# A change to a kernel

A Trainium2 kernel in Tile for eight cores. Each change is traced through the code before it is run; then its result is given, and at the end why.

## The inputs

From the reference program:

~~~python
kernel_name = 'mk_perceiver_d1_seqx_r4_b1bd10'
~~~

The reference program's inputs, by name, type and shape, before any split over the cores:

~~~text
x: bfloat16 [32, 64, 256]
ctx_1024: bfloat16 [32, 1601, 256]
L0_xattn_ws_w: bfloat16 [256, 4096]
L0_xattn_sa_wq: bfloat16 [256, 256]
L0_xattn_sa_wk: bfloat16 [256, 256]
L0_xattn_sa_wv: bfloat16 [256, 256]
L0_xattn_qa_q: bfloat16 [64, 256]
L0_xattn_qa_wk: bfloat16 [256, 256]
L0_xattn_qa_wv: bfloat16 [256, 256]
L0_xattn_mn_w: bfloat16 [64, 256]
L0_xattn_hn_w: bfloat16 [64, 256]
L0_attn_Wq: bfloat16 [256, 256]
L0_attn_bq: bfloat16 [256]
L0_attn_Wk1: bfloat16 [256, 256]
L0_attn_bk1: bfloat16 [256]
L0_attn_Wk2: bfloat16 [256, 256]
L0_attn_bk2: bfloat16 [256]
L0_attn_Wv1: bfloat16 [256, 256]
L0_attn_bv1: bfloat16 [256]
L0_attn_Wv2: bfloat16 [256, 256]
L0_attn_bv2: bfloat16 [256]
L0_attn_g1: bfloat16 [16]
L0_attn_g2: bfloat16 [16]
L0_attn_g3: bfloat16 [16]
L0_attn_g4: bfloat16 [16]
L0_attn_ln_g: bfloat16 [256]
L0_attn_ln_b: bfloat16 [256]
L0_attn_Wo: bfloat16 [256, 256]
L0_attn_bo: bfloat16 [256]
L0_ffn_router_weight: bfloat16 [8, 256]
L0_ffn_router_bias: bfloat16 [8]
L0_ffn_gate_up_proj: bfloat16 [8, 1024, 256]
L0_ffn_gate_up_proj_bias: bfloat16 [8, 1024]
L0_ffn_down_proj: bfloat16 [8, 256, 512]
L0_ffn_down_proj_bias: bfloat16 [8, 256]
~~~

## The kernel

This version passes the check below. Parts that the changes do not touch are left out, as marked.

~~~python
import math
from contextlib import ExitStack
import concourse.bass as bass
import concourse.tile as tile
from concourse import mybir
BF = mybir.dt.bfloat16
F32 = mybir.dt.float32
AF = mybir.ActivationFunctionType
OP = mybir.AluOpType
AX = mybir.AxisListType
ALL8 = ("core_a", "core_b", "hbm")
GROUPS = [list(range(8))]
PRE = "L0_attn_"
def input_shard_spec():
    spec = {
        "x": (ALL8, None, None),
        "ctx_1024": (ALL8, None, None),
        "L0_xattn_ws_w": (None, ALL8),
        "L0_ffn_gate_up_proj": (ALL8, None, None),
        "L0_ffn_down_proj": (ALL8, None, None),
    }
    for w in ("Wq", "Wk1", "Wv1", "Wk2", "Wv2", "Wo"):
        spec[PRE + w] = (ALL8, None)
    return spec
class Pinned:
    def __init__(self, tc, eng):
        self.tc, self.eng, self.on = tc, eng, True
    def __getattr__(self, name):
        f = getattr(self.eng, name)
        def call(*a, **k):
            r = f(*a, **k)
            return self.tc.keep_in_program_order(r) if self.on and hasattr(r, "ins") else r
        return call
class Lane:
    def __init__(self, tc, eng):
        self.tc, self.eng, self.prev = tc, eng, None
    def __getattr__(self, name):
        f = getattr(self.eng, name)
        def call(*a, **k):
            r = f(*a, **k)
            if hasattr(r, "ins"):
                if self.prev is not None:
                    dep = mybir.DependencyInfo(mybir.DependencyClass.NoSync, mybir.DependencyReason.DATA)
                    self.tc.add_manual_dep(r.ins, self.prev.name, dep, reason="lane")
                self.prev = r.ins
            return r
        return call
class Op:
    def __init__(self, eng, cost, reads=(), w=None, al=None, fr=None, serial=True, favor=0.0, slack=0.0):
        self.eng, self.cost, self.reads, self.w = eng, cost, reads, w
        self.al, self.fr, self.serial = al, fr, serial
        self.slot = None
        self.favor, self.slack = favor, slack
class Sched:
    HOP = 0.16
    SAME = {"P": 0.0, "V": 0.12, "A": 0.12, "G": 0.1, "-": 0.0}
    def __init__(self, now, rings):
        self.free = dict.fromkeys("PVAG", now)
        self.done = {}
        self.now = now
        self.ring = rings
        self.ref = []
    def at(self, label, t):
        self.done[label] = (t, "-")
    def when(self, st, op):
        best = None
        for e, c in zip(op.eng, op.cost if isinstance(op.cost, tuple) else (op.cost,) * len(op.eng)):
# ... lines 68 to 89 left out
        for st in live:
# ... lines 91 to 105 left out
    def drive(self, *streams):
        live = []
        for g, pen in streams:
            kind = pen if isinstance(pen, str) else ""
            st = {"g": g, "pen": 0.0 if kind else pen, "last": None, "op": None, "n": 0, "lead": kind == "lead", "follow": kind == "follow"}
            st["op"] = next(g, None)
            if st["op"] is not None:
                live.append(st)
        while live:
            pick = None
            for st in live:
                b = self.when(st, st["op"])
                if b is None:
                    continue
                key = b[0] + st["pen"]
                if st["pen"] > 0.0 and b[2] != "-":
                    key += self.hold(live, b)
                if pick is None or key < pick[0]:
                    pick = (key, st, b)
            assert pick is not None, [(s["op"].eng, s["op"].reads, s["op"].al) for s in live]
            _, st, (t, c, e) = pick
            op = st["op"]
            end = t + c
            if e != "-":
                self.free[e] = end
            st["last"] = (end, e)
            st["n"] += 1
            if st["lead"]:
                self.ref.append((e, c))
            if op.w is not None:
                self.done[op.w] = (end, e)
            if op.al:
                op.slot = (op.al, self.ring[op.al][0])
                self.ring[op.al][0] += 1
            op.eng = e
            if op.fr:
                self.ring[op.fr[0]][1][op.fr[1]] = end
            try:
                st["op"] = st["g"].send(op)
            except StopIteration:
                live.remove(st)
def kernel(tc, ins, outs):
    nc = tc.nc
    out = outs[0]
    G, SP = nc.gpsimd, nc.sync
    PE, V, A = Pinned(tc, nc.tensor), Pinned(tc, nc.vector), Pinned(tc, nc.scalar)
    GP = Pinned(tc, nc.gpsimd)
    LP, LV, LA = Lane(tc, nc.tensor), Lane(tc, nc.vector), Lane(tc, nc.scalar)
    NE = 3072
    O_DN = 2048
    NW = 1024
    NA = 384
    CH = ((0, 104), (104, 97))
    with (
        tc.tile_pool(name="const", bufs=1) as cp,
        tc.tile_pool(name="work", bufs=2) as wp,
        tc.tile_pool(name="ps", bufs=2, space=bass.MemoryType.PSUM) as pm,
        tc.tile_pool(name="chain", bufs=2, space=bass.MemoryType.PSUM) as pc,
        tc.tile_pool(name="pacc", bufs=2, space=bass.MemoryType.PSUM) as pa,
        tc.tile_pool(name="tp", bufs=2, space=bass.MemoryType.PSUM) as pt_,
    ):
        def T(shape, dt, name):
            return cp.tile(shape, dt, name=name)
        ph1 = ExitStack()
        p1 = ph1.enter_context(tc.tile_pool(name="ph1", bufs=1))
        early = ExitStack()
        ep = early.enter_context(tc.tile_pool(name="early", bufs=1))
        def T1(shape, dt, name):
            return p1.tile(shape, dt, name=name)
        def TE(shape, dt, name):
            return ep.tile(shape, dt, name=name)
        def mmps(name):
            return pm.tile([128, 512], F32, name=name, tag="mm")
        def chps(t, name):
            return pc.tile([128, 512], F32, name=name, tag="ch") if t else pt_.tile([128, 512], F32, name=name, tag="tp")
        def chtp(t, name):
            return pc.tile([128, 1024], BF, name=name, tag="ch") if t else pt_.tile([128, 1024], BF, name=name, tag="tp")
        def accps(name):
            return pa.tile([128, 512], F32, name=name, tag="acc")
        def tpps(name):
            return pt_.tile([128, 1024], BF, name=name, tag="tp")
        A.preload_act_table_set("exp_and_others")
        wz = cp.tile([128, 512], BF, name="wz")
        V.memset(wz[:], 0.0)
        wps = [None]
        def warm(n):
            if wps[0] is None:
                wps[0] = accps("warm")
            for _ in range(n):
                PE.matmul(wps[0][:], wz[:, 0:128], wz[:], start=True, stop=True)
# ... lines 196 to 203 left out
        def ld_ctx(eng, b):
            eng.dma_start(ctxn0[:, b, :], ctx[b, 0:832, :].rearrange("(n r) d -> n (r d)", r=8))
            eng.dma_start(ctxn1[0:96, b, :], ctx[b, 832:1600, :].rearrange("(n r) d -> n (r d)", r=8))
# ... lines 207 to 213 left out
        NB = 1024 + 256 + 8
        brow = T([128, NB], BF, "brow")
# ... lines 216 to 227 left out
        GP.affine_select(out=ident[:], in_=ident[:], compare_op=OP.is_equal, fill=0.0, base=0, pattern=[[-1, 128]], channel_multiplier=1)
# ... lines 229 to 251 left out
        CT = T1([128, 16, 4, 202], BF, "CT")
        e0 = T([128, 128], BF, "e0")
        bones = T([128, 128], F32, "bones")
        Pp = [T([128, 202], BF, "Pp%d" % t) for t in range(2)]
        mhalf = T([128, 1], F32, "mhalf")
# ... lines 257 to 261 left out
        def early_consts():
            V.memset(CT[:, 2:16, :, 200:201], 0.0)
            V.memset(bones[:], 0.0)
            for h in range(2):
                V.memset(bones[64 * h:64 * h + 64, 64 * h:64 * h + 64], 1.0 / 64)
            for t in range(2):
                V.memset(Pp[t][:], 0.0)
            V.memset(mhalf[:], -0.5)
        evn = [0]
        def evac(dst, src):
            evn[0] += 1
            if evn[0] % 2:
                V.tensor_copy(dst, src)
            else:
                A.copy(dst, src)
# ... lines 277 to 291 left out
        es = T1([128, NE], BF, "es")
        gall = T1([128, 8, 256], BF, "gall")
        w2all = T1([128, 8, NW], BF, "w2all")
        wat = T([128, 8, NA], BF, "wat")
        wall = T([128, 8, NE], BF, "wall")
        bc = ExitStack()
        cc = bc.enter_context(tc.collective(replica_groups=GROUPS, shared_outs=[gall[:], w2all[:], wat[:], wall[:]], sems=4))
        def bcast(i, dst, src):
            inc = cc.remote_dma_broadcast_einops(dst[:], src, remote_sem=cc.sems[i], repeat="R p f -> S p R f")
            if True:
                tc.keep_in_program_order(cc.last_trigger)
            return lambda: cc.wait_inc(cc.sems[i], inc, acquire=[dst[:]])
        warm(2)
        p = mmps("p_g")
# ... lines 306 to 314 left out
        GP.affine_select(out=E16[:], in_=E16[:], compare_op=OP.is_ge, fill=0.0, base=0, pattern=[[1, 256]], channel_multiplier=-16)
        GP.affine_select(out=E16[:], in_=E16[:], compare_op=OP.is_ge, fill=0.0, base=15, pattern=[[-1, 256]], channel_multiplier=16)
# ... lines 317 to 330 left out
        def prep_wa():
            p = tpps("p_wa")
            pv = p[:, 0:384].rearrange("p (c w i) -> p c w i", c=2, w=6)
            for ch in range(2):
                PE.transpose(p[:, 192 * ch:192 * ch + 128], wa[:, 128 * ch:128 * ch + 128], ident[:])
                PE.transpose(p[:, 192 * ch + 128:192 * ch + 192], wb[:, 128 * ch:128 * ch + 128], ident[0:64, 0:64])
            esw = was[:].rearrange("p (c w i) -> p c w i", c=2, w=6)
            V.tensor_tensor(out=esw[:, :, 0:5, :], in0=pv[:, :, 0:5, :], in1=idl[:].unsqueeze(2).to_broadcast([128, 2, 5, 32]), op=OP.add)
            V.tensor_copy(esw[:, :, 5, :], pv[:, :, 5, :])
            return bcast(2, wat, was[:])
        waits = []
        def prep_expert():
# ... lines 343 to 353 left out
            evac(es[:, O_DN:O_DN + 1024], p[:])
            waits.append(bcast(3, wall, es[:]))
        def ctx_T(b, ks=(4, 8, 12, 0)):
            for k0 in ks:
# ... lines 358 to 360 left out
                for kk in range(4):
                    k = k0 + kk
                    L = 97 if k < 2 else 96
# ... lines 364 to 370 left out
        def w2tile(k, ab):
            return 4 * ab + k // 4, k % 4
        PT = [T([104, 2, 2, 2, 64], BF, "PT%d" % t) for t in range(2)]
        def scores(t, sc, ks=range(16)):
            for k in ks:
                for ab in range(2):
                    R, ft = w2tile(k, ab)
                    for j in range(2):
                        PE.matmul(sc[64 * j:64 * j + 64, 0:200], gall[:, R, ft * 64:ft * 64 + 64],
                                  CT[:, k, 2 * t + j, ab:ab + 200], start=(k == START[t] and ab == 0), stop=(k == STOP[t] and ab == 1))
        START, STOP = (4, 4), (3, 3)
        def softmax(t, sc):
            mx = wp.tile([128, 1], F32, name="mx")
            V.tensor_reduce(out=mx[:], in_=sc[:, 0:200], axis=AX.X, op=OP.max)
            nb = wp.tile([128, 1], F32, name="nb")
            V.tensor_scalar(out=nb[:], in0=mx[:], scalar1=-1.0 / 16, scalar2=None, op0=OP.mult)
            pe = wp.tile([128, 200], F32, name="pe", bufs=1)
            sm = wp.tile([128, 1], F32, name="sm")
            yield
            A.activation(pe[:], sc[:, 0:200], AF.Exp, bias=nb[:], scale=1.0 / 16, accum_out=sm[:])
            yield
            V.reciprocal(sm[:], sm[:])
            V.tensor_scalar(out=Pp[t][:, 1:201], in0=pe[:], scalar1=sm[:], scalar2=None, op0=OP.mult)
        def probs_T(t):
            p = tpps("p_pt")
            for c, (m0, L) in enumerate(CH):
                for ab in range(2):
                    PE.transpose(p[0:L, (2 * c + ab) * 128:(2 * c + ab + 1) * 128], Pp[t][:, m0 + 1 - ab:m0 + 1 - ab + L], ident[:])
            for c, (m0, L) in enumerate(CH):
                for j in range(2):
                    V.tensor_copy(PT[t][0:L, c, j, :, :], p[0:L, 256 * c:256 * c + 256].rearrange("p (a j q) -> p j a q", a=2, j=2)[:, j])
        xln = T([128, 2, 256], F32, "xln")
        def rsig(dst, src, eps):
            l = wp.tile([128, 1], F32, name="lnt", bufs=6)
            V.tensor_scalar(out=l[:], in0=src, scalar1=eps, scalar2=None, op0=OP.add)
            G.tensor_tensor(out=dst, in0=l[:], in1=mhalf[:], op=OP.pow)
        def lnorm(dst, src):
            st = wp.tile([128, 6], F32, name="st", bufs=4)
            V.bn_stats(out=st[:], in_=src)
            mv = wp.tile([128, 2], F32, name="mv", bufs=4)
            V.bn_aggr(out=mv[:], in_=st[:])
            rs = wp.tile([128, 1], F32, name="rs", bufs=4)
            rsig(rs[:], mv[:, 1:2], 1e-05)
            V.tensor_scalar(out=dst, in0=src, scalar1=mv[:, 0:1], scalar2=rs[:], op0=OP.subtract, op1=OP.mult)
        x1 = T([128, 2, 256], F32, "x1")
        VA = {"V": V, "A": A}
        def cpy(e):
            return V.tensor_copy if e == "V" else A.copy
        mem, memi, PWT, pws = {}, {}, {}, {}
        def mem_pe(t):
            for g in range(10):
                if g < 8:
                    o_ = yield Op("P", 0.268, reads=(("PT", t), ("ev", t, g - 4)) if g >= 4 else (("PT", t),), al="mm", serial=False)
                    if g == 0:
                        pwp[0] = pwp[0] or ph1.enter_context(tc.tile_pool(name="pwp", bufs=8, reuse_waits="tile"))
                    p = mmps("pw")
                    pws[t, g] = (p, o_.slot)
                    for kk in range(2):
                        if kk:
                            yield Op("P", 0.268, w=("pw", t, g))
                        k = 2 * g + kk
                        for j in range(2):
                            b = 2 * t + j
                            for c, (m0, L) in enumerate(CH):
                                if c == 1 and k >= 2:
                                    L = 96
                                src = ctxn0 if c == 0 else ctxn1
                                o = (2 * kk + j) * 128
                                PE.matmul(p[:, o:o + 128], src[0:L, b, 128 * k:128 * k + 128],
                                          PT[t][0:L, c, j, :, :].rearrange("p a q -> p (a q)"), start=(c == 0), stop=(c == 1))
                if g >= 2:
                    o_ = yield Op("P", 0.268, reads=(("ev", t, g - 2), "w2"), al="acc" if g == 2 else None, serial=False)
                    if g == 2:
                        if "w2" not in waited:
                            waited.add("w2")
                            wait_w2()
                        mem[t] = accps("mem")
                        memi[t] = o_.slot
                    for k in (2 * g - 4, 2 * g - 3):
                        if k % 2:
                            yield Op("P", 0.268, w=("mem", t) if g == 9 else ("fold", t, g - 2))
                        for ab in range(2):
                            R, ft = w2tile(k, ab)
                            PE.matmul(mem[t][:, 0:256], PWT[t, g - 2][:, k % 2, ab].rearrange("p j q -> p (j q)"),
                                      w2all[:, R, ft * 256:ft * 256 + 256], start=(k == 0 and ab == 0), stop=(k == 15 and ab == 1))
        def mem_ev(t):
            for g in range(8):
                prev = [("fold", 0, g) if g < 7 else ("mem", 0)] if t else []
                o_ = yield Op("A" if t else "VA", 0.54 if t else (0.68, 0.54), reads=[("pw", t, g)] + prev, w=("ev", t, g), fr=None, serial=False)
                p, slot = pws[t, g]
                PWT[t, g] = pwp[0].tile([128, 2, 2, 2, 64], BF, name="PWT")
                pv = p[:].rearrange("p (k j a q) -> p k a j q", k=2, j=2, a=2)
                for kk in range(2):
                    cpy(o_.eng)(PWT[t, g][:, kk], pv[:, kk])
                S.ring["mm"][1][slot[1]] = S.free[o_.eng]
        pwp = [None]
        waited = set()
        def ln(key, dst, src, fr=None):
            yield Op("V", 0.34)
            st = wp.tile([128, 6], F32, name="st" + key, bufs=1)
            V.bn_stats(out=st[:], in_=src)
            yield Op("V", 0.07)
            mv = wp.tile([128, 2], F32, name="mv" + key, bufs=1)
            V.bn_aggr(out=mv[:], in_=st[:])
            rs = yield from rsq(key, mv[:, 1:2], 1e-05)
            yield Op("V", 0.32, fr=fr)
            V.tensor_scalar(out=dst, in0=src, scalar1=mv[:, 0:1], scalar2=rs[:], op0=OP.subtract, op1=OP.mult)
        def rsq(key, src, eps):
            yield Op("V", 0.07)
            l = wp.tile([128, 1], F32, name="lnt" + key, bufs=1)
            V.tensor_scalar(out=l[:], in0=src, scalar1=eps, scalar2=None, op0=OP.add)
            yield Op("G", 0.51)
            r = wp.tile([128, 1], F32, name="rs" + key, bufs=1)
            GP.tensor_tensor(out=r[:], in0=l[:], in1=mhalf[:], op=OP.pow)
            return r
        def x_ln():
            yield Op("-", 0.0, reads=("xt",))
            for t in range(2):
                yield from ln("x", xln[:, t, :], xt[:, t, :])
                yield Op("A", 0.36)
                junk = wp.tile([128, 256], BF, name="junk%d" % t, bufs=1)
                A.activation(junk[:], xln[:, t, :], AF.Square, scale=1.0 / 16, accum_out=sq[:, t, 3:4])
                yield Op("V", 0.07, w=("xln", t))
                V.tensor_scalar(out=sq[:, t, 3:4], in0=sq[:, t, 3:4], scalar1=1.1920929e-07, scalar2=None, op0=OP.add)
                yield Op("G", 0.62, w=("u1", t), serial=False, reads=(("xln", t),))
                GP.tensor_tensor(out=u1[:, t, :], in0=xln[:, t, :], in1=hnw[:], op=OP.mult)
        sq = T([128, 2, 4], F32, "sq")
        sqs = T([128, 2, 4], F32, "sqs")
        u1 = T([128, 2, 256], F32, "u1")
        def post_mem(t):
            key = str(t)
            yield Op("-", 0.0, reads=(("mem", t), ("xln", t)), w=("pm", t))
            m = mem[t]
            yield Op("A", 0.36, w=("sq0", t))
            junk = wp.tile([128, 256], BF, name="junk" + key, bufs=1)
            A.activation(junk[:], m[:, 0:256], AF.Square, scale=1.0 / 16, accum_out=sq[:, t, 0:1])
            yield Op("V", 0.34, reads=(("pm", t),), w=("a", t), serial=False)
            a = wp.tile([128, 256], F32, name="h" + key, bufs=1)
            V.tensor_tensor(out=a[:], in0=m[:, 0:256], in1=mnw[:], op=OP.mult)
            av[t] = a
            yield Op("P", 0.1, reads=(("sq0", t),), w=("ms", t), serial=False)
            PE.matmul(m[:, 256:257], bones[:], sq[:, t, 0:1], start=True, stop=True)
            yield Op("V", 0.4, reads=(("a", t),), w=("sq1", t), serial=False)
            junv = wp.tile([128, 256], BF, name="xn" + key, bufs=1)
            V.scalar_tensor_tensor(out=junv[:], in0=a[:], scalar=2.0 / 256, in1=xln[:, t, :], op0=OP.mult, op1=OP.mult, accum_out=sq[:, t, 1:2])
            yield Op("-", 0.0, reads=(("ms", t),), serial=False)
            r = yield from rsq(key, m[:, 256:257], 1.1920929e-07)
            yield Op("-", 0.0, w=("r", t))
            yield Op("P", 0.1, reads=(("sq1", t), ("sq2", t)), w=("s3", t), serial=False)
            PE.matmul(m[:, 257:260], bones[:], sq[:, t, 1:4], start=True, stop=True)
            yield Op("V", 0.07, reads=(("s3", t),), w=("s3c", t), fr=memi[t], serial=False)
            V.tensor_copy(sqs[:, t, 1:4], m[:, 257:260])
            yield Op("V", 0.07, reads=(("s3c", t), ("r", t)), serial=False)
            t1 = wp.tile([128, 1], F32, name="ss" + key, bufs=2)
            V.tensor_scalar(out=t1[:], in0=sqs[:, t, 2:3], scalar1=r[:], scalar2=sqs[:, t, 1:2], op0=OP.mult, op1=OP.add)
            yield Op("V", 0.07, w=("h2", t))
            h2 = wp.tile([128, 1], F32, name="ss" + key, bufs=2)
            V.tensor_scalar(out=h2[:], in0=t1[:], scalar1=r[:], scalar2=sqs[:, t, 3:4], op0=OP.mult, op1=OP.add)
            yield Op("G", 0.51, w=("hr", t))
            hr = wp.tile([128, 1], F32, name="hr" + key, bufs=1)
            GP.tensor_tensor(out=hr[:], in0=h2[:], in1=mhalf[:], op=OP.pow)
            yield Op("V", 0.4, reads=(("u2", t), ("u1", t), ("r", t)), w=("w", t), serial=False)
            V.scalar_tensor_tensor(out=a[:], in0=u2s[t][:], scalar=r[:], in1=u1[:, t, :], op0=OP.mult, op1=OP.add)
            yield Op("V", 0.4, reads=(("hr", t),))
            V.scalar_tensor_tensor(out=x1[:, t, :], in0=a[:], scalar=hr[:], in1=xt[:, t, :], op0=OP.mult, op1=OP.add)
        pcols = T([128, 70], F32, "pcols")
        bu1 = T([128, 32], F32, "bu1")
        bg1 = T([128, 32], F32, "bg1")
        gE = T([16, 2, 256], BF, "gE")
# ... lines 540 to 547 left out
        def consts_g2():
            GP.memset(e0[:], 0.0)
            GP.memset(e0[0:1, :], 1.0)
            GP.memset(bo1[:], 0.0)
            for h in range(2):
                GP.memset(bo1[64 * h:64 * h + 64, 64 * h:64 * h + 64], 1.0)
        def consts_v():
            V.memset(o16[:], 1.0 / 64)
            V.tensor_copy(gcf[:], gcol[:])
            for i in range(2):
                V.tensor_scalar(out=gE[:, i, :], in0=E16[:], scalar1=gcf[:, 2 * i:2 * i + 1], scalar2=None, op0=OP.mult)
# ... lines 559 to 573 left out
        def consts_e(p2, p3):
            V.tensor_scalar(out=bu1[:], in0=pcols[:, 0:64].rearrange("p (e u i) -> p e u i", e=8, u=2)[:, :, 1, :],
                            scalar1=1.0, scalar2=None, op0=OP.add)
            V.tensor_scalar(out=bg1[:], in0=pcols[:, 0:64].rearrange("p (e u i) -> p e u i", e=8, u=2)[:, :, 0, :],
                            scalar1=1.702, scalar2=None, op0=OP.mult)
            V.tensor_copy(g13[:], p2[:])
            V.tensor_copy(gp[:], p3[:, 0:8].rearrange("p (a b) -> p a b", a=2))
            for ch in range(2):
                V.tensor_scalar(out=bqg[:, ch:ch + 1], in0=pcols[:, 64 + ch:65 + ch], scalar1=gp[:, ch, 3:4], scalar2=gp[:, ch, 1:2], op0=OP.mult, op1=OP.add)
            for i in range(4):
                V.tensor_scalar(out=mask4[:, 128 * i:128 * i + 128], in0=p3[:, 128:256], scalar1=1.0 / 64, scalar2=None, op0=OP.mult)
        def W(w, ch):
            o = ch * 192 + w * 32
            return wat[:, :, o:o + 32]
        wqT = T([128, 2, 256], BF, "wqT")
        def mk_wq():
            yield Op("-", 0.0, reads=("wat",))
            for ch in range(2):
                yield Op("G", 0.6, w="wq")
                GP.tensor_copy(wqT[:, ch, :].rearrange("p (r i) -> p r i", r=8), W(0, ch))
        x2 = T([128, 2, 256], F32, "x2")
        hnT = T([128, 2, 256], BF, "hnT")
        acc = T([128, 2, 256], F32, "acc")
        cw = T([128, 2, 8], F32, "cw")
        def kv_bias(t, half):
            o_ = yield Op("P", 0.27, al=CH_T[t], serial=False)
            p = chps(t, "p_kv")
            PE.matmul(p[:], e0[:], brow[:, 512 * half:512 * half + 512], start=True, stop=False)
            return p, o_.slot
        def to_T(t, src, w=None):
            o_ = yield Op("P", 0.2, al=CH_T[t], w=w)
            p = chtp(t, "p_t")
            for ch in range(2):
                PE.transpose(p[:, 128 * ch:128 * ch + 128], src[:, 128 * ch:128 * ch + 128], ident[:])
            return p, o_.slot
        CH_T = ("tp", "ch")
        kvs, sms, p12s, qTs, qgs, uvs, xnTs, av, u2s = {}, {}, {}, {}, {}, {}, {}, {}, {}
        def q_side(t):
            key = str(t)
            o_ = yield Op("P", 0.3, al="ch", reads=(("xnT", t), "wq") + ((("ps", t, 1),) if t else ()), w=("pq", t))
            qTs[t] = wp.tile([128, 2, 128], BF, name="qT" + key, bufs=1)
            qgs[t] = wp.tile([128, 2, 128], BF, name="qg" + key, bufs=1)
# ... lines 616 to 625 left out
        def p12_side(t):
            for j in range(2):
                yield Op("G", 0.62, reads=(("sm", t, j),), w=("p12", t, j))
                p12s[t, j] = wp.tile([128, 256], BF, name="p12%d" % t, bufs=2)
                GP.tensor_tensor(out=p12s[t, j][:], in0=sms[t, j][:, 0:256], in1=sms[t, j][:, 256:512], op=OP.mult)
        def uv_side(t):
            o_ = yield Op("P", 0.3, al=CH_T[t], reads=(("ps", t, 1),))
            p = chps(t, "p_uv")
            for i in range(2):
                PE.matmul(p[:, 256 * i:256 * i + 256], bo1[:], kvs[t][:, 3 - 2 * i, :], start=True, stop=True)
            yield Op("V", 0.6, fr=o_.slot, w=("uv", t))
            uvs[t] = wp.tile([128, 512], BF, name="uvk%d" % t, bufs=1)
            V.tensor_tensor(out=uvs[t][:], in0=p[:], in1=g13[:], op=OP.mult)
        def pm_side(t):
            yield Op("A", 0.36, reads=(("a", t),), w=("sq2", t))
            junk = wp.tile([128, 256], BF, name="junk%d" % t, bufs=1)
            A.activation(junk[:], av[t][:], AF.Square, scale=1.0 / 16, accum_out=sq[:, t, 2:3])
        def u2_side(t):
            o_ = yield Op("VG", (0.34, 0.62), reads=(("sq1", t),), w=("u2", t))
            u2s[t] = wp.tile([128, 256], F32, name="hw%d" % t, bufs=1)
            (V if o_.eng == "V" else GP).tensor_tensor(out=u2s[t][:], in0=av[t][:], in1=hnw[:], op=OP.mult)
        def sides(t):
            return [(f(t), 0.0) for f in (q_side, pm_side, u2_side, p12_side, uv_side)]
        def attn(t):
            key = str(t)
            C = CH_T[t]
            def tl(shape, dt, name, bufs=1):
                return wp.tile(shape, dt, name=name + key, bufs=bufs)
            xn = tl([128, 256], BF, "xn")
            yield from ln(key, xn[:], x1[:, t, :])
            p, sl = yield from to_T(t, xn, ("pxn", t))
            xnT = tl([128, 2, 128], BF, "xnT")
            xnTs[t] = xnT
            ps = [(yield from kv_bias(t, 0))]
            o_ = yield Op("VA", (0.25, 0.28), favor=0.3 if t else 0.0, fr=sl, w=("xnT", t), reads=(("pxn", t),), serial=False)
            cpy(o_.eng)(xnT[:], p[:, 0:256].rearrange("p (a b) -> p a b", a=2))
            kv = tl([128, 4, 256], BF, "kv")
            for half in range(2):
                if half:
                    ps.append((yield from kv_bias(t, 1)))
                o_ = yield Op("P", 0.53, w=("pkv", t, half), reads=(("xnT", t), "wat"), serial=False)
                p, sl = ps[half]
                for ch in range(2):
                    o = ch * 192 + (1 + 2 * half) * 32
# ... lines 670 to 691 left out
            for ch in range(2):
                for j in range(2):
                    q = slice(64 * j, 64 * j + 64)
                    PE.matmul(p[q, :].rearrange("p (i c e) -> p i c e", i=2, c=2)[:, :, ch, :], qTs[t][:, ch, q],
                              sms[t, j][:].rearrange("p (i c e) -> p i c e", i=2, c=2)[:, :, ch, :], start=True, stop=True)
            for i in range(2):
                yield Op("V", 0.33, fr=o_.slot if i else None, reads=(("po", t), ("uv", t)), w=("y", t, i), serial=False)
                uv = uvs[t]
                V.tensor_tensor(out=uv[:, 256 * i:256 * i + 256], in0=p[:, 256 * i:256 * i + 256], in1=uv[:, 256 * i:256 * i + 256], op=OP.mult)
                if i == 0:
                    sao = (yield Op("P", 0.3, al=C, reads=(("qg", t), ("p12", t, 0), ("p12", t, 1)), w=("po4", t), serial=False)).slot
                    pao = chps(t, "p_o4")
                    PE.matmul(pao[:, 0:256], wz[:, 0:128], wz[:, 0:256], start=True, stop=False)
                    for ch in range(2):
                        c = slice(128 * ch, 128 * ch + 128)
                        for j in range(2):
                            q = slice(64 * j, 64 * j + 64)
                            PE.matmul(pao[q, c], qgs[t][:, ch, q], p12s[t, j][:, c], start=False, stop=False)
            for i in range(2):
                yield Op("P", 0.135, reads=(("y", t, i), ("po4", t)), serial=False, w=("ao", t))
                PE.matmul(pao[:, 0:256], ident[:], uv[:, 256 * i:256 * i + 256], start=False, stop=(i == 1))
            n = tl([128, 256], BF, "xn")
            yield from ln(key, n[:], pao[:, 0:256], fr=sao)
            p, sl = yield from to_T(t, n)
            nT = tl([128, 2, 128], BF, "xnT")
            o_ = yield Op("VA", (0.52, 0.56), fr=sl, favor=0.3 if t else 0.0)
            for ch in range(2):
                pt, sc_, bi = p[:, 128 * ch:128 * ch + 128], pcols[:, 66 + ch:67 + ch], pcols[:, 68 + ch:69 + ch]
                if o_.eng == "V":
                    V.tensor_scalar(out=nT[:, ch, :], in0=pt, scalar1=sc_, scalar2=bi, op0=OP.mult, op1=OP.add)
                else:
                    A.activation(nT[:, ch, :], pt, AF.Identity, bias=bi, scale=sc_)
            o_ = yield Op("P", 0.45, al=C)
            p = chps(t, "p_o2")
            PE.matmul(p[:, 0:256], e0[:], brow[:, 1024:1280], start=True, stop=False)
            for ch in range(2):
                PE.matmul(p[:, 0:256], nT[:, ch, :], W(5, ch), start=False, stop=(ch == 1))
            yield Op("V", 0.34, fr=o_.slot)
            V.tensor_tensor(out=x2[:, t, :], in0=p[:, 0:256], in1=x1[:, t, :], op=OP.add)
            hn = tl([128, 256], BF, "xn")
            yield from ln(key, hn[:], x2[:, t, :])
            p, sl = yield from to_T(t, hn)
            o_ = yield Op("VA", (0.25, 0.28), favor=0.3 if t else 0.0, fr=sl, w=("hnT", t))
            cpy(o_.eng)(hnT[:, :, 128 * t:128 * t + 128], p[:, 0:256].rearrange("p (a b) -> p a b", a=2))
        def router(t):
            key = str(t)
            def tl(shape, dt, name):
                return wp.tile(shape, dt, name=name + key, bufs=1)
            o_ = yield Op("P", 0.1, al=CH_T[t])
            p = chps(t, "p_r")
            PE.matmul(p[:, 0:8], e0[:], brow[:, 1280:1288], start=True, stop=False)
            for dh in range(2):
                PE.matmul(p[:, 0:8], hnT[:, dh, 128 * t:128 * t + 128], rwT[:, dh, :], start=False, stop=(dh == 1))
            lg, m8, nm, ex, th = (tl([128, n], F32, nme) for n, nme in ((8, "lg"), (8, "m8"), (1, "nm"), (8, "ex"), (8, "th")))
            yield Op("V", 0.07, fr=o_.slot)
# ... lines 747 to 770 left out
            p = pa.tile([128, 1024], BF, name="p_c", tag="acc")
# ... lines 772 to 781 left out
        SMAX = 1.702 * 7.0 / (1.0 + math.exp(-1.702 * 7.0))
        pg, pu, fs, fu, fh, pd = {}, {}, {}, {}, {}, {}
        LAG = 3
        def ffn_pe(t):
            for e in range(8 + LAG):
                if e < 8:
                    for g, dst, al in ((0, pg, "mm"), (1, pu, "tp")):
# ... lines 789 to 792 left out
                        if "wall" not in waited:
                            waited.add("wall")
                            open_ffn()
                        p = mmps("p_gt") if g == 0 else pt_.tile([128, 512], F32, name="p_up", tag="tp")
# ... lines 797 to 813 left out
        def back(t, e, n, name):
            i = 8 * t + e - n
            return [(name, i // 8, i % 8)] if i >= 0 else []
        def ffn_gate(t):
            for e in range(8):
                for it in range(4):
                    yield Op("A", 0.25, reads=[("pg", t, e)] + back(t, e, 4, "fh"), w=("fs", t, e) if it == 3 else None, serial=False)
                    if it == 0:
                        p, slot = pg[t, e]
                        s = fp[0].tile([128, 512], BF, name="fs")
                    f = slice(128 * it, 128 * it + 128)
                    A.activation(s[:, f], p[:, f], AF.Silu, bias=bg1[:, 4 * e + it:4 * e + it + 1], scale=1.702)
                S.ring["mm"][1][slot[1]] = S.free["A"]
                fs[t, e] = s
        def ffn_upb(t):
            for e in range(8):
# ... lines 830 to 832 left out
                u = fp[0].tile([128, 512], BF, name="fu")
# ... lines 834 to 842 left out
        def ffn_act(t):
            for e in range(8):
# ... lines 845 to 851 left out
                if True:
                    for f in (slice(0, 256), slice(256, 512)):
                        o_ = yield Op("VG", (0.2, 0.62), reads=[("fuc", t, e), ("fsc", t, e)] + back(t, e, 4, "pd"), w=("fh", t, e) if f.start else None, serial=False)
                        if f.start == 0:
                            h = fp[0].tile([128, 512], BF, name="fh")
                        (V if o_.eng == "V" else GP).tensor_tensor(out=h[:, f], in0=s[:, f], in1=u[:, f], op=OP.mult)
# ... lines 858 to 860 left out
        def ffn_acc(t):
            for e in range(8):
                yield Op("V", 0.4, reads=(("pd", t, e), ("acc", t, e - 1)), w=("acc", t, e), serial=False)
                p, slot = pd[t, e]
                dst = yo[:, 256 * t:256 * t + 256] if e == 7 else acc[:, t, :]
                V.scalar_tensor_tensor(out=dst, in0=p[:, 0:256], scalar=cw[:, t, e:e + 1], in1=acc[:, t, :], op0=OP.mult, op1=OP.add)
                S.ring["acc"][1][slot[1]] = S.free["V"]
        def run(*gens):
            for g in gens:
                for _ in g:
                    pass
        def T_ops(b):
            for k0 in (4, 8, 12, 0):
                o_ = yield Op("P", 0.42, reads=("ctx%d" % b,), al=CH_T[b // 3], w=("pct", b, k0), serial=False)
                sl = o_.slot
                p = chtp(b // 3, "p_ct")
                pv = p[:, 0:808].rearrange("p (k n) -> p k n", k=4)
                for kk in range(4):
                    k = k0 + kk
                    L = 97 if k < 2 else 96
                    PE.transpose(pv[:, kk, 0:104], ctxn0[:, b, 128 * k:128 * k + 128], ident[0:104, 0:104])
                    PE.transpose(pv[:, kk, 104:104 + L], ctxn1[0:L, b, 128 * k:128 * k + 128], ident[0:L, 0:L])
                o_ = yield Op("VA", (0.5, 0.76), favor=0.3 if b > 1 else 0.0, fr=sl, w=("CT", b, k0), serial=False, reads=(("pct", b, k0),))
                if k0 == 0:
                    cpy(o_.eng)(CT[:, 0:2, b, 0:201], pv[:, 0:2, 0:201])
                    cpy(o_.eng)(CT[:, 2:4, b, 0:200], pv[:, 2:4, 0:200])
                else:
                    cpy(o_.eng)(CT[:, k0:k0 + 4, b, 0:200], pv[:, :, 0:200])
        scs = {}
        def S1_ops():
            for k0 in (4, 8, 12, 0):
                for k in range(k0, k0 + 4):
                    o_ = yield Op("P", 0.22, reads=(("CT", 2, k0), ("CT", 3, k0)), al="acc" if k == 4 else None, w="sc1", serial=False)
                    if k == 4:
                        scs[1] = (accps("sc"), o_.slot)
                    scores(1, scs[1][0], (k,))
            yield from sm_ops(1)
        def sm_ops(t):
            sc, slot = scs[t]
            yield Op("V", 0.3)
            mx = wp.tile([128, 1], F32, name="mx", bufs=2)
            V.tensor_reduce(out=mx[:], in_=sc[:, 0:200], axis=AX.X, op=OP.max)
            yield Op("V", 0.07)
            nb = wp.tile([128, 1], F32, name="nb", bufs=2)
            V.tensor_scalar(out=nb[:], in0=mx[:], scalar1=-1.0 / 16, scalar2=None, op0=OP.mult)
            yield Op("A", 0.4, fr=slot)
            pe = wp.tile([128, 200], F32, name="pe", bufs=1)
            sm = wp.tile([128, 1], F32, name="sm", bufs=2)
# ... lines 909 to 922 left out
        def wa_ops():
            o_ = yield Op("P", 0.3, reads=("ctx3",), al="tp")
            p = tpps("p_wa")
            pv = p[:, 0:384].rearrange("p (c w i) -> p c w i", c=2, w=6)
            for ch in range(2):
                PE.transpose(p[:, 192 * ch:192 * ch + 128], wa[:, 128 * ch:128 * ch + 128], ident[:])
                PE.transpose(p[:, 192 * ch + 128:192 * ch + 192], wb[:, 128 * ch:128 * ch + 128], ident[0:64, 0:64])
            esw = was[:].rearrange("p (c w i) -> p c w i", c=2, w=6)
            yield Op("V", 0.35, fr=o_.slot)
            V.tensor_tensor(out=esw[:, :, 0:5, :], in0=pv[:, :, 0:5, :], in1=idl[:].unsqueeze(2).to_broadcast([128, 2, 5, 32]), op=OP.add)
            V.tensor_copy(esw[:, :, 5, :], pv[:, :, 5, :])
            yield Op("G", 1.0, w="wa_sent")
            bcast(2, wat, was[:])()
            yield Op("-", 5.0, w="wat")
        def expert_ops():
            for dh in range(2):
                o_ = yield Op("P", 0.55, reads=("gun",), al="ch", serial=False)
                sl = o_.slot
                p = chtp(1, "p_gu")
                for j in range(8):
                    PE.transpose(p[:, 128 * j:128 * j + 128], gun[:, j, 128 * dh:128 * dh + 128], ident[:])
                o_ = yield Op("VA", (0.62, 0.92), favor=0.8, fr=sl, w=("es", dh))
                cpy(o_.eng)(es[:, 1024 * dh:1024 * dh + 1024], p[:])
            o_ = yield Op("P", 0.55, reads=("dnn",), al="ch", serial=False)
            sl = o_.slot
            p = chtp(1, "p_dn")
            for it in range(4):
                for dt in range(2):
                    PE.transpose(p[:, it * 256 + dt * 128:it * 256 + dt * 128 + 128], dnn[:, dt, 128 * it:128 * it + 128], ident[:])
            o_ = yield Op("VA", (0.62, 0.92), favor=0.8, fr=sl, w=("es", 2))
            cpy(o_.eng)(es[:, O_DN:O_DN + 1024], p[:])
            yield Op("G", 1.0, reads=(("es", 0), ("es", 1), ("es", 2), "wa_sent"))
            waits.append(bcast(3, wall, es[:]))
            yield Op("-", 18.5, w="wall")
        GP.dma_start(gun[:], ins["L0_ffn_gate_up_proj"][0].rearrange("(a p) m -> p a m", p=128))
        GP.dma_start(dnn[:], ins["L0_ffn_down_proj"][0].rearrange("(a p) m -> p a m", p=128))
        consts_g2()
        early.close()
        S = Sched(15.8, {"tp": [0, {}], "mm": [0, {}], "ch": [0, {}], "acc": [1, {0: 0.0}]})
        for label, at in (("ctx0", 15.8), ("ctx1", 20.3), ("ctx2", 25.0), ("ctx3", 26.5), ("g", 19.7), ("w2", 32.6), ("gun", 33.0), ("dnn", 34.0),
                          ("E16", 19.1), ("prow", 16.0), ("xt", 21.3)):
            S.at(label, at)
        def warm_ops():
            while ("CT", 1, 0) not in S.done:
                yield Op("P", 0.27, slack=0.1)
                warm(1)
        def warm_mid():
            yield Op("-", 0.0, reads=(("mem", 1),))
            while ("hnT", 0) not in S.done and ("acc", 0, -1) not in S.done:
                yield Op("P", 0.14, slack=0.12)
                PE.matmul(mem[1][:, 256 + 32:512], wz[:, 0:128], wz[:, 0:224], start=True, stop=True)
        def S0_ops():
            yield Op("-", 0.0, reads=("g",))
            wait_g()
            for k in (tuple(range(4, 16)) + (0, 1, 2, 3)):
                o_ = yield Op("P", 0.22, reads=(("CT", 0, k // 4 * 4), ("CT", 1, k // 4 * 4)), al="acc" if k == 4 else None, serial=False)
                if k == 4:
                    scs[0] = (accps("sc"), o_.slot)
                scores(0, scs[0][0], (k,))
            yield from sm_ops(0)
        def const_ops():
            o_ = yield Op("P", 0.25, reads=("prow",), al="tp")
            p = tpps("p_pr")
            PE.transpose(p[:, 0:128], prow[:], ident[:])
            for dh in range(2):
                PE.transpose(p[:, 128 + 8 * dh:136 + 8 * dh], rwn[:, 128 * dh:128 * dh + 128], ident[0:8, 0:8])
            yield Op("V", 0.14)
            V.tensor_copy(pcols[:], p[:, 0:70])
            yield Op("V", 0.07, fr=o_.slot)
            V.tensor_copy(rwT[:], p[:, 128:144].rearrange("p (a b) -> p a b", a=2))
            yield Op("V", 0.65, reads=("E16",))
            consts_v()
            og = yield Op("P", 0.28, al="ch")
            p2 = chps(1, "p_og")
            for i in range(2):
                PE.matmul(p2[:, 256 * i:256 * i + 256], o16[:], gE[:, i, :], start=True, stop=True)
            yield Op("A", 0.55, fr=og.slot)
            A.copy(g13[:], p2[:])
            ogp = yield Op("P", 0.1, al="ch")
            p3 = chps(1, "p_gp")
            for ch in range(2):
                PE.matmul(p3[:, 4 * ch:4 * ch + 4], E16[:, 128 * ch:128 * ch + 128], gcol[:], start=True, stop=True)
            PE.matmul(p3[:, 128:256], E16[:, 0:128], E16[:, 0:128], start=True, stop=True)
            yield Op("V", 0.09)
            V.tensor_scalar(out=bu1[:], in0=pcols[:, 0:64].rearrange("p (e u i) -> p e u i", e=8, u=2)[:, :, 1, :],
                            scalar1=1.0, scalar2=None, op0=OP.add)
            yield Op("V", 0.09)
            V.tensor_scalar(out=bg1[:], in0=pcols[:, 0:64].rearrange("p (e u i) -> p e u i", e=8, u=2)[:, :, 0, :],
                            scalar1=1.702, scalar2=None, op0=OP.mult)
            yield Op("V", 0.07)
            V.tensor_copy(gp[:], p3[:, 0:8].rearrange("p (a b) -> p a b", a=2))
            for ch in range(2):
                yield Op("V", 0.19)
                V.tensor_scalar(out=bqg[:, ch:ch + 1], in0=pcols[:, 64 + ch:65 + ch], scalar1=gp[:, ch, 3:4], scalar2=gp[:, ch, 1:2], op0=OP.mult, op1=OP.add)
            for i in range(4):
                yield Op("V", 0.2, fr=ogp.slot if i == 3 else None, w="consts" if i == 3 else None)
                V.tensor_scalar(out=mask4[:, 128 * i:128 * i + 128], in0=p3[:, 128:256], scalar1=1.0 / 64, scalar2=None, op0=OP.mult)
        ph2 = ExitStack()
        fp, yall, coll = [None], [], [None]
        def open_ffn():
            ph1.close()
            fp[0] = ph2.enter_context(tc.tile_pool(name="ffn", bufs=4, reuse_waits="tile"))
            waits[0]()
            bc.close()
            yall.extend(fp[0].tile([128, 8, 256], BF, name="yall%d" % t, bufs=1) for t in range(2))
            coll[0] = ph2.enter_context(tc.collective(replica_groups=GROUPS, shared_outs=[y[:] for y in yall], sems=2))
        ov = out[:, :, :].rearrange("(r t b) n d -> (b n) r t d", r=8, t=2)
        def send(t):
            yield Op("G", 1.0, reads=(("acc", t, 7),))
            cc = coll[0]
            inc = cc.remote_dma_broadcast_einops(yall[t][:], yo[:, 256 * t:256 * t + 256], remote_sem=cc.sems[t], repeat="R p f -> S p R f")
            tc.keep_in_program_order(cc.last_trigger)
            cc.wait_inc(cc.sems[t], inc, acquire=[yall[t][:]])
            SP.dma_start(ov[:, :, t], yall[t][:])
        def chain(t):
            yield from post_mem(t)
            yield from attn(t)
            yield from router(t)
        ffn = lambda t: [(g(t), 0.05 + 0.05 * t) for g in (ffn_pe, ffn_gate, ffn_upb, ffn_act, ffn_acc)]
        S.drive((S0_ops(), -0.3), (chain(0), "lead"), (chain(1), "follow"), *sides(0), *sides(1),
                (T_ops(0), -0.2), (T_ops(1), -0.2), (const_ops(), -0.1), (wa_ops(), -0.5),
                (T_ops(2), -0.2), (T_ops(3), -0.2), (S1_ops(), -0.2), (expert_ops(), -0.15), (mem_ev(0), -0.1), (mem_pe(0), -0.1),
                (mem_ev(1), 0.0), (mem_pe(1), 0.0),
                (x_ln(), 0.3), (mk_wq(), 0.5), (warm_ops(), 0.15), (warm_mid(), 0.1),
                *ffn(0), *ffn(1), (send(0), 0.0), (send(1), 0.0))
        ph2.close()
~~~

## The check

Each version is built for the chip and then run in the instruction-level simulator with its race detector on. The run must end, and the outputs must be finite and agree with the reference within bounds. A version can fail by a data race, a semaphore race, a deadlock, NaN or inf, wrong values, a read of memory that it has not written, or a refusal by the build. The simulator fills memory that was never written with NaN and refuses most reads of bytes that still belong to an earlier tile. Tile gives a tile its slot at its first write; tiles of one tag take their slots in the order in which the code first writes them, while other ready work may be reordered; a deadlock over slots is found when the kernel is built.

## Change 1, to the kernel above

~~~diff
--- before.py
+++ after.py
@@ -476,20 +476,17 @@
             yield Op("V", 0.32, fr=fr)
             V.tensor_scalar(out=dst, in0=src, scalar1=mv[:, 0:1], scalar2=rs[:], op0=OP.subtract, op1=OP.mult)
         def rsq(key, src, eps):
-            yield Op("V", 0.07)
-            l = wp.tile([128, 1], F32, name="lnt" + key, bufs=1)
-            V.tensor_scalar(out=l[:], in0=src, scalar1=eps, scalar2=None, op0=OP.add)
             yield Op("G", 0.51)
             r = wp.tile([128, 1], F32, name="rs" + key, bufs=1)
-            GP.tensor_tensor(out=r[:], in0=l[:], in1=mhalf[:], op=OP.pow)
+            GP.scalar_tensor_tensor(out=r[:], in0=src, scalar=eps, in1=mhalf[:], op0=OP.add, op1=OP.pow)
             return r
         def x_ln():
             yield Op("-", 0.0, reads=("xt",))
             for t in range(2):
                 yield from ln("x", xln[:, t, :], xt[:, t, :])
-                yield Op("A", 0.36)
-                junk = wp.tile([128, 256], BF, name="junk%d" % t, bufs=1)
-                A.activation(junk[:], xln[:, t, :], AF.Square, scale=1.0 / 16, accum_out=sq[:, t, 3:4])
+                yield Op("V", 0.4)
+                junk = wp.tile([128, 256], BF, name="xn%d" % t, bufs=1)
+                V.scalar_tensor_tensor(out=junk[:], in0=xln[:, t, :], scalar=1.0 / 256, in1=xln[:, t, :], op0=OP.mult, op1=OP.mult, accum_out=sq[:, t, 3:4])
                 yield Op("V", 0.07, w=("xln", t))
                 V.tensor_scalar(out=sq[:, t, 3:4], in0=sq[:, t, 3:4], scalar1=1.1920929e-07, scalar2=None, op0=OP.add)
                 yield Op("G", 0.62, w=("u1", t), serial=False, reads=(("xln", t),))
@@ -514,7 +511,10 @@
             junv = wp.tile([128, 256], BF, name="xn" + key, bufs=1)
             V.scalar_tensor_tensor(out=junv[:], in0=a[:], scalar=2.0 / 256, in1=xln[:, t, :], op0=OP.mult, op1=OP.mult, accum_out=sq[:, t, 1:2])
             yield Op("-", 0.0, reads=(("ms", t),), serial=False)
-            r = yield from rsq(key, m[:, 256:257], 1.1920929e-07)
+            yield Op("V", 0.07)
+            ms = wp.tile([128, 1], F32, name="lnt" + key, bufs=1)
+            V.tensor_copy(ms[:], m[:, 256:257])
+            r = yield from rsq(key, ms[:], 1.1920929e-07)
             yield Op("-", 0.0, w=("r", t))
             yield Op("P", 0.1, reads=(("sq1", t), ("sq2", t)), w=("s3", t), serial=False)
             PE.matmul(m[:, 257:260], bones[:], sq[:, t, 1:4], start=True, stop=True)
@@ -533,6 +533,7 @@
             V.scalar_tensor_tensor(out=a[:], in0=u2s[t][:], scalar=r[:], in1=u1[:, t, :], op0=OP.mult, op1=OP.add)
             yield Op("V", 0.4, reads=(("hr", t),))
             V.scalar_tensor_tensor(out=x1[:, t, :], in0=a[:], scalar=hr[:], in1=xt[:, t, :], op0=OP.mult, op1=OP.add)
+            yield Op("-", 0.0, w=("x1", t))
         pcols = T([128, 70], F32, "pcols")
         bu1 = T([128, 32], F32, "bu1")
         bg1 = T([128, 32], F32, "bg1")
@@ -644,8 +645,25 @@
             o_ = yield Op("VG", (0.34, 0.62), reads=(("sq1", t),), w=("u2", t))
             u2s[t] = wp.tile([128, 256], F32, name="hw%d" % t, bufs=1)
             (V if o_.eng == "V" else GP).tensor_tensor(out=u2s[t][:], in0=av[t][:], in1=hnw[:], op=OP.mult)
+        x1b = T([128, 2, 256], F32, "x1b")
+        ob = T([128, 256], F32, "ob")
+        lnbb = T([128, 2, 128], BF, "lnbb")
+        def ob_ops():
+            yield Op("G", 0.8, reads=("consts",))
+            for ch in range(2):
+                GP.tensor_copy(lnbb[:, ch, :], pcols[:, 68 + ch:69 + ch].to_broadcast([128, 128]))
+            o_ = yield Op("P", 0.45, reads=("wat",), al="ch")
+            p = chps(1, "p_ob")
+            PE.matmul(p[:, 0:256], e0[:], brow[:, 1024:1280], start=True, stop=False)
+            for ch in range(2):
+                PE.matmul(p[:, 0:256], lnbb[:, ch, :], W(5, ch), start=False, stop=(ch == 1))
+            yield Op("V", 0.34, fr=o_.slot, w="ob")
+            V.tensor_copy(ob[:], p[:, 0:256])
+        def x1b_side(t):
+            yield Op("G", 0.62, reads=(("x1", t), "ob", ("xnT", t)), w=("x1b", t))
+            GP.tensor_tensor(out=x1b[:, t, :], in0=x1[:, t, :], in1=ob[:], op=OP.add)
         def sides(t):
-            return [(f(t), 0.0) for f in (q_side, pm_side, u2_side, p12_side, uv_side)]
+            return [(f(t), 0.0) for f in (q_side, pm_side, u2_side, p12_side, uv_side, x1b_side)]
         def attn(t):
             key = str(t)
             C = CH_T[t]
@@ -711,23 +729,32 @@
                 yield Op("P", 0.135, reads=(("y", t, i), ("po4", t)), serial=False, w=("ao", t))
                 PE.matmul(pao[:, 0:256], ident[:], uv[:, 256 * i:256 * i + 256], start=False, stop=(i == 1))
             n = tl([128, 256], BF, "xn")
-            yield from ln(key, n[:], pao[:, 0:256], fr=sao)
+            yield Op("V", 0.34)
+            st = wp.tile([128, 6], F32, name="st" + key, bufs=1)
+            V.bn_stats(out=st[:], in_=pao[:, 0:256])
+            yield Op("V", 0.07, w=("mv2", t))
+            mv = wp.tile([128, 2], F32, name="mw" + key, bufs=1)
+            V.bn_aggr(out=mv[:], in_=st[:])
+            yield Op("G", 0.51, w=("rs2", t))
+            rs = wp.tile([128, 1], F32, name="rt" + key, bufs=1)
+            GP.scalar_tensor_tensor(out=rs[:], in0=mv[:, 1:2], scalar=1e-05, in1=mhalf[:], op0=OP.add, op1=OP.pow)
+            yield Op("V", 0.32, fr=sao, reads=(("mv2", t),), w=("cn", t), serial=False)
+            V.tensor_scalar(out=n[:], in0=pao[:, 0:256], scalar1=mv[:, 0:1], scalar2=None, op0=OP.subtract)
             p, sl = yield from to_T(t, n)
             nT = tl([128, 2, 128], BF, "xnT")
             o_ = yield Op("VA", (0.52, 0.56), fr=sl, favor=0.3 if t else 0.0)
             for ch in range(2):
-                pt, sc_, bi = p[:, 128 * ch:128 * ch + 128], pcols[:, 66 + ch:67 + ch], pcols[:, 68 + ch:69 + ch]
+                pt, sc_ = p[:, 128 * ch:128 * ch + 128], pcols[:, 66 + ch:67 + ch]
                 if o_.eng == "V":
-                    V.tensor_scalar(out=nT[:, ch, :], in0=pt, scalar1=sc_, scalar2=bi, op0=OP.mult, op1=OP.add)
+                    V.tensor_scalar(out=nT[:, ch, :], in0=pt, scalar1=sc_, scalar2=None, op0=OP.mult)
                 else:
-                    A.activation(nT[:, ch, :], pt, AF.Identity, bias=bi, scale=sc_)
-            o_ = yield Op("P", 0.45, al=C)
+                    A.activation(nT[:, ch, :], pt, AF.Identity, scale=sc_)
+            o_ = yield Op("P", 0.35, al=C)
             p = chps(t, "p_o2")
-            PE.matmul(p[:, 0:256], e0[:], brow[:, 1024:1280], start=True, stop=False)
-            for ch in range(2):
-                PE.matmul(p[:, 0:256], nT[:, ch, :], W(5, ch), start=False, stop=(ch == 1))
-            yield Op("V", 0.34, fr=o_.slot)
-            V.tensor_tensor(out=x2[:, t, :], in0=p[:, 0:256], in1=x1[:, t, :], op=OP.add)
+            for ch in range(2):
+                PE.matmul(p[:, 0:256], nT[:, ch, :], W(5, ch), start=(ch == 0), stop=(ch == 1))
+            yield Op("V", 0.4, fr=o_.slot, reads=(("rs2", t), ("x1b", t)))
+            V.scalar_tensor_tensor(out=x2[:, t, :], in0=p[:, 0:256], scalar=rs[:], in1=x1b[:, t, :], op0=OP.mult, op1=OP.add)
             hn = tl([128, 256], BF, "xn")
             yield from ln(key, hn[:], x2[:, t, :])
             p, sl = yield from to_T(t, hn)
@@ -1041,8 +1068,8 @@
         ffn = lambda t: [(g(t), 0.05 + 0.05 * t) for g in (ffn_pe, ffn_gate, ffn_upb, ffn_act, ffn_acc)]
         S.drive((S0_ops(), -0.3), (chain(0), "lead"), (chain(1), "follow"), *sides(0), *sides(1),
                 (T_ops(0), -0.2), (T_ops(1), -0.2), (const_ops(), -0.1), (wa_ops(), -0.5),
-                (T_ops(2), -0.2), (T_ops(3), -0.2), (S1_ops(), -0.2), (expert_ops(), -0.15), (mem_ev(0), -0.1), (mem_pe(0), -0.1),
+                (mem_ev(0), -0.8), (mem_pe(0), -0.8), (T_ops(2), 0.0), (T_ops(3), 0.0), (expert_ops(), -0.1), (S1_ops(), 0.0),
                 (mem_ev(1), 0.0), (mem_pe(1), 0.0),
-                (x_ln(), 0.3), (mk_wq(), 0.5), (warm_ops(), 0.15), (warm_mid(), 0.1),
+                (x_ln(), 0.3), (mk_wq(), 0.5), (ob_ops(), 0.3), (warm_ops(), 0.15), (warm_mid(), 0.1),
                 *ffn(0), *ffn(1), (send(0), 0.0), (send(1), 0.0))
         ph2.close()
~~~

### Trace

1. The hunks, in order:
 - `rsq`: the V add and the `lnt` tile go, and one GP `scalar_tensor_tensor` (add, then pow) replaces them.
 - `x_ln`: the square sum moves from A (tag `junk%d`) to V (tag `xn%d`), with accumulator `sq[:, t, 3:4]`.
 - `post_mem`: PSUM column 256 is copied to an SBUF tile `lnt<t>`, and a label `("x1", t)` is added.
 - New tiles `x1b`, `ob`, `lnbb`; new streams `ob_ops` (one `ch` PSUM slot) and `x1b_side`.
 - `attn`: the second layer norm is split, with tags `mw` and `rt`. Scaling by `rs` moves past the output projection. The two biases move into `ob`.
 - `drive`: `mem_ev(0)`/`mem_pe(0)` get -0.8; `T_ops(2)`, `T_ops(3)`, `S1_ops` get 0.0; `expert_ops` gets -0.1; `ob_ops` is added at 0.3.

2. Does the Pool engine now read PSUM? `rsq` has two kinds of caller. `ln` passes `mv[:, 1:2]`, an SBUF tile. `post_mem` formerly passed `m[:, 256:257]`, which is PSUM; it now runs `V.tensor_copy(ms[:], m[:, 256:257])` and passes `ms[:]`. The split norm passes `mv[:, 1:2]`, also SBUF. The Trainium skill's PSUM page says GpSimd cannot touch PSUM, and no call does. `x1b_side` reads `x1` and `ob`, both SBUF, and `lnbb` is made from `pcols`, SBUF. The form (src + eps) pow -0.5 keeps the old value. Pool already runs pow in `tensor_tensor`; the Trainium skill does not say whether Pool takes the fused form, so a small build risk remains.

3. `x_ln` squares. The old value was the sum of (x/16)^2, which is the sum of x^2/256. The new one is `(xln * 1/256) * xln` summed, the same. Tag `xn0` has one buffer, shared by this junk tile, `junv` in `post_mem`, and `xn`, `n`, `hn` in `attn`. Is the order of first writes consistent with releases? The junk for t=0 is written only by its V instruction. `post_mem(0)` starts behind `("xln", 0)`, so `junv` is written later. `xn` of `attn` follows `junv`, and its release needs only the transposes of `to_T`, emitted before `n` is written. `n` in turn is released by its transposes before `hn`. No tile of the tag waits on something emitted after its successor.

4. `ms` uses tag `lnt0`/`lnt1`, whose former user is gone. The bones matmul that writes column 256 precedes it through label `("ms", t)`. A later matmul into 257:260 with `start=True` clears bits, not data, and writes other columns; it comes after the copy in V's dependencies or touches disjoint bytes in the same bank, and Tile serializes same-bank pairs of two engines. `r` (tag `rs0`) is last read by the `w` op, before the layer norm in `attn` takes that tag.

5. `ob_ops` arithmetic. `lnbb[:, ch, m]` is the bias at channel (ch, partition) for every m. As lhsT [128,128] against `W(5, ch)`, viewed as [128, 8, 32] = 256 columns, it gives the bias times Wo in each row. The first matmul, `e0` with `brow[:, 1024:1280]`, adds the output bias with `start=True`. So `ob` is both biases. Three of the inputs exist: `pcols` is copied in `const_ops` before `consts` is set; `wat` is labelled after the wait of `bcast(2...)()`; `e0` is filled by `consts_g2` before `drive`. The bf16 rounding of the bias is small. All of `lnbb` is filled by two Pool copies, ch = 0 and 1, and Tile orders them before the PE reads.

6. Split norm. Old: ((y-mean)*rs*s + b) @ Wo + bo + x1. New: rs * ((y-mean)*s @ Wo) + ob + x1. `rs` is per partition, and the partitions of `p_o2` are tokens, so the scalar is applied on the right axis. The matmul with ch=0 has `start=True` and ch=1 has `stop=True`, over columns 0:256. `scalar_tensor_tensor` has one PSUM tensor, `p`, and one SBUF tensor, `x1b`; the Trainium skill allows one PSUM tensor input. `rt` is one tile per t and lives until x2. Both tokens halves t=0,1 index `x1b[:, t, :]`.

7. Is x2 ever emitted before `x1b` or `rs`? Its Op reads `("rs2", t)` and `("x1b", t)`. `rs2` comes from the same generator, earlier. `x1b_side` waits on `("x1", t)`, which the added zero-cost Op sets after the x1 instruction is emitted, on `"ob"`, and on `("xnT", t)`. `drive` sends into the generator directly after setting `done`, so the instruction follows its label at once. No cycle exists: `ob` needs `consts` and `wat` only, neither of which depends on the chains. The lines of `when` are left out, so label gating is read from its use.

8. Slots of `ch` (two buffers). `ob_ops` takes one and frees it at its V copy, which needs no other slot. `attn(1)` holds `p_o` while asking for `pao`; with `ob` holding the other since before `p_o`, the V copy still runs and frees it. The cn op carries `fr=sao`, and it is the last read of `pao`; `bn_stats` comes before it. The ring count stays true.

9. Reordered `acc` slots. `warm` is index 0, `sc0` 1. With -0.8, `mem[0]` may become 2 and `sc1` 3, instead of the reverse; `mem[1]` stays 4, as it needs PT1 after `sc1`. Could `warm` still be written after index 2 begins? `warm_ops` leaves one pending Op when `("CT", 1, 0)` is set. Between that point and `mem[0]` lie the last scores of `S0_ops`, softmax, the probability transposes and the w2 label at 32.6, so the pending warm is picked long before. Index 4 now needs `mem[0]` free: its last printed read is the `s3c` copy in `post_mem(0)`, which depends on `sq1`, `sq2` and nothing of t=1. Index 3 needs `sc0`, freed in its softmax. `mem_pe(0)` needs, beside its `acc` slot, `mm` slots, its own freed by `mem_ev(0)`, so likely no circle.

10. Waits of collectives. `wait_w2` may move relative to `S1_ops` or the expert broadcast, but its send was issued before `drive` on every core, so a wait cannot block its own source. `bcast(3...)` still reads `wa_sent`.

11. Space: `x1b` 2048 bytes, `ob` 1024, `lnbb` 512 per partition; the total cannot be formed from the printed lines.

12. Weighing. No fault was found. The riskiest new access is x2 reading `x1b` and `rs` made by Pool, closed by `reads=(("rs2", t), ("x1b", t))` with Tile's semaphores. Left over are the fused Pool instruction, the space and the hidden scheduler lines. The forecast is a pass.

Verdict before the run: it passes the check (chance of passing: 82 in 100).

### Result

The version was refused by the build.

~~~text
ValueError: I-505: Engine Pool is invalid for TensorScalarPtr instruction. Must be DVE. A scalar_tensor_tensor runs only on the Vector engine (DVE), and the compiler refuses the program. Use nc.vector.scalar_tensor_tensor
~~~

## Trying a fix

Step 2 left this open and step 12 carried it as the fused Pool risk. I-505 names Pool and TensorScalarPtr: both `GP.scalar_tensor_tensor` calls, in `rsq` and in the split norm of `attn`, are refused. The eps add must be a V instruction again, in place so that tag `lnt` is not taken twice.

~~~diff
--- before.py
+++ after.py
@@ -477,7 +477,9 @@
             V.tensor_scalar(out=dst, in0=src, scalar1=mv[:, 0:1], scalar2=rs[:], op0=OP.subtract, op1=OP.mult)
         def rsq(key, src, eps):
+            yield Op("V", 0.07)
+            V.tensor_scalar(out=src, in0=src, scalar1=eps, scalar2=None, op0=OP.add)
             yield Op("G", 0.51)
             r = wp.tile([128, 1], F32, name="rs" + key, bufs=1)
-            GP.scalar_tensor_tensor(out=r[:], in0=src, scalar=eps, in1=mhalf[:], op0=OP.add, op1=OP.pow)
+            GP.tensor_tensor(out=r[:], in0=src, in1=mhalf[:], op=OP.pow)
             return r
         def x_ln():
@@ -736,7 +738,9 @@
             mv = wp.tile([128, 2], F32, name="mw" + key, bufs=1)
             V.bn_aggr(out=mv[:], in_=st[:])
+            yield Op("V", 0.07)
+            V.tensor_scalar(out=mv[:, 1:2], in0=mv[:, 1:2], scalar1=1e-05, scalar2=None, op0=OP.add)
             yield Op("G", 0.51, w=("rs2", t))
             rs = wp.tile([128, 1], F32, name="rt" + key, bufs=1)
-            GP.scalar_tensor_tensor(out=rs[:], in0=mv[:, 1:2], scalar=1e-05, in1=mhalf[:], op0=OP.add, op1=OP.pow)
+            GP.tensor_tensor(out=rs[:], in0=mv[:, 1:2], in1=mhalf[:], op=OP.pow)
             yield Op("V", 0.32, fr=sao, reads=(("mv2", t),), w=("cn", t), serial=False)
             V.tensor_scalar(out=n[:], in0=pao[:, 0:256], scalar1=mv[:, 0:1], scalar2=None, op0=OP.subtract)
~~~

Pool keeps only the `tensor_tensor` pow that the passing kernel already ran. The add overwrites `mv[:, 1:2]` or `ms[:]`, whose old value nobody else reads, and the mean column stays untouched. No tile or tag is added. The refusal may have hidden a later fault: the unformed space total, or a slot circle from the new order of `drive`, which the two restored V steps also shift slightly. A pass is likelier than not. Chance of passing: 77 in 100.

The patched version was refused by the build.

~~~text
ValueError: Not enough space for pool "early" with 7 kb per partition, max_allocated=0 in MemoryType.SB. There was 4.71875 kb per partition left
Pool allocated at kernel.py:172
~~~

### A second try, on top of the first

The first fault is gone; I-505 had hidden this one, whose total step 11 left open. Pool `early` asks 7 kb and finds 4.71875 kb, so it lacks 2.28125 kb. Change 1 adds `x1b` 2048, `ob` 1024 and `lnbb` 512 bytes to `const`, 3.5 kb in all, kept for the whole kernel. Without them 8.21875 kb are left. Dropping `x1b` and a little more would satisfy `early`, but `pwp`, opened after `early` closes, likely from the same room, takes 8 tiles of 1024 bytes, 8 kb. So here all three are to share old bytes. `x2` is unused until the step that reads `x1b`, and can hold that sum. `gE` reserves 1024 bytes on every partition, names 16 partitions, and is last read, as printed, before `consts`: it can hold `lnbb` and a bf16 `ob`.

~~~diff
--- before.py
+++ after.py
@@ -540,5 +540,6 @@
         bu1 = T([128, 32], F32, "bu1")
         bg1 = T([128, 32], F32, "bg1")
-        gE = T([16, 2, 256], BF, "gE")
+        gEf = T([128, 2, 256], BF, "gE")
+        gE = gEf[0:16, :, :]
         gcf = T([16, 4], F32, "gcf")
         o16 = T([16, 128], BF, "o16")
@@ -648,7 +649,6 @@
             u2s[t] = wp.tile([128, 256], F32, name="hw%d" % t, bufs=1)
             (V if o_.eng == "V" else GP).tensor_tensor(out=u2s[t][:], in0=av[t][:], in1=hnw[:], op=OP.mult)
-        x1b = T([128, 2, 256], F32, "x1b")
-        ob = T([128, 256], F32, "ob")
-        lnbb = T([128, 2, 128], BF, "lnbb")
+        ob = gEf[:, 0, :]
+        lnbb = gEf[:, 1, :].rearrange("p (a b) -> p a b", a=2)
         def ob_ops():
             yield Op("G", 0.8, reads=("consts",))
@@ -661,8 +661,8 @@
                 PE.matmul(p[:, 0:256], lnbb[:, ch, :], W(5, ch), start=False, stop=(ch == 1))
             yield Op("V", 0.34, fr=o_.slot, w="ob")
-            V.tensor_copy(ob[:], p[:, 0:256])
+            V.tensor_copy(ob, p[:, 0:256])
         def x1b_side(t):
             yield Op("G", 0.62, reads=(("x1", t), "ob", ("xnT", t)), w=("x1b", t))
-            GP.tensor_tensor(out=x1b[:, t, :], in0=x1[:, t, :], in1=ob[:], op=OP.add)
+            GP.tensor_tensor(out=x2[:, t, :], in0=x1[:, t, :], in1=ob, op=OP.add)
         def sides(t):
             return [(f(t), 0.0) for f in (q_side, pm_side, u2_side, p12_side, uv_side, x1b_side)]
@@ -759,5 +759,5 @@
                 PE.matmul(p[:, 0:256], nT[:, ch, :], W(5, ch), start=(ch == 0), stop=(ch == 1))
             yield Op("V", 0.4, fr=o_.slot, reads=(("rs2", t), ("x1b", t)))
-            V.scalar_tensor_tensor(out=x2[:, t, :], in0=p[:, 0:256], scalar=rs[:], in1=x1b[:, t, :], op0=OP.mult, op1=OP.add)
+            V.scalar_tensor_tensor(out=x2[:, t, :], in0=p[:, 0:256], scalar=rs[:], in1=x2[:, t, :], op0=OP.mult, op1=OP.add)
             hn = tl([128, 256], BF, "xn")
             yield from ln(key, hn[:], x2[:, t, :])
~~~

The three tiles give back 3.5 kb, which leaves 8.21875 kb: enough for the 7 kb of `early` and the 8 kb of `pwp`. The label `consts` puts the writes of `lnbb` behind the matmuls on `gE`, and the in-place sum in `x2` matches element by element. New risks are the bf16 rounding of `ob`, a left-out use of `gE` or `x2`, and a slot circle from the reordered `drive`. A pass is likelier. Chance of passing: 77 in 100.

The patched version passed the check.

The run confirms both repairs together, on no chip: the build takes the program and the values agree. The patch cures both faults. It gives up the fused add on Pool and `ob` in F32. The first try's "must be a V instruction again" is too strong: Pool runs `tensor_tensor` with `op=OP.add` in `x1b_side`, so an added eps tile could have served. That all three tiles had to share bytes stays a guess at left-out lines.

## Why change 1 failed

The build decides by instruction and engine together, as its first message states; the message names no operand, shape or value. Before the change `rsq` kept to this by a `V.tensor_scalar` and a Pool `tensor_tensor`.

The second rule is also the build's: a pool must fit beside the pools open with it, and a tile in a pool with `bufs=1` and its own name keeps its bytes while that pool is open. Before the change `const` did not hold the three new tiles.

On a chip. The build refuses this version, so no program exists and nothing reaches a chip.

The trace in hindsight. Step 2 went wrong. It noted that "Pool already runs pow in `tensor_tensor`", which is a different instruction, and left the fused form as "a small build risk", though the build decides exactly that. The code gave a warning: every printed `scalar_tensor_tensor` of the passing kernel is on `V`, while `GP` computes with `tensor_tensor`, `tensor_copy`, `memset` and `affine_select`. That is evidence, not proof; the refusal itself is stated only by the message.

Step 11 counted the three new tiles of `const` rightly, but left out the small tiles `mw` and `rt` that the change adds to `work` for each `t`. It could not form the total, which the second run showed to be too large. Step 12 carried that risk and still forecast a pass at 82.

Step 10 says the sends behind `wait_w2` were issued before `drive`, which rests on no printed line.

To carry over. When a change fuses two operations into one instruction and leaves it on another engine, check that this very instruction exists there: Pool running `tensor_tensor` with pow says nothing about `scalar_tensor_tensor`, which the build allows only on Vector. When it also adds tiles to a pool that stays open, look first for bytes already dead, since a total that cannot be formed is an open risk.
